# A change to a kernel

A Trainium2 kernel in Tile. Each change is traced through the code before it is run; then its result is given, and at the end why.

## The inputs

The reference program's inputs, by name, type and shape:

~~~text
x: float32 [3125, 256]
src: int32 [103125]
dst: int32 [103125]
edge_type_500: int32 [103125]
L0_gnn_mask_embed: float32 [256]
L0_gnn_Wl: float32 [3, 256, 256]
L0_gnn_Wr: float32 [3, 256, 256]
L0_gnn_b: float32 [3, 256]
L0_gnn_gamma: float32 [3, 256]
L0_gnn_beta: float32 [3, 256]
L0_gnn_rmean: float32 [3, 256]
L0_gnn_rvar: float32 [3, 256]
L0_ffn_gate_w: float32 [256, 16]
L0_ffn_gate_b: float32 [16]
L0_ffn_w1: float32 [16, 256, 512]
L0_ffn_b1: float32 [16, 512]
L0_ffn_w2: float32 [16, 512, 256]
L0_ffn_b2: float32 [16, 256]
L0_ffn_gamma: float32 [256]
L0_ffn_beta: float32 [256]
L1_gnn_relation_emb: float32 [500, 256]
L1_gnn_msg_w: float32 [4, 64, 64]
L1_gnn_msg_b: float32 [4, 64]
L1_gnn_upd_w: float32 [4, 64, 64]
L1_gnn_upd_b: float32 [4, 64]
L1_gnn_gate_w: float32 [1, 256]
L1_gnn_gate_b: float32 [1]
L1_ffn_Wr: float32 [256, 8]
L1_ffn_br: float32 [8]
L1_ffn_ln_g: float32 [8, 256]
L1_ffn_ln_b: float32 [8, 256]
L1_ffn_W1: float32 [8, 256, 1024]
L1_ffn_b1: float32 [8, 1024]
L1_ffn_W2: float32 [8, 1024, 256]
L1_ffn_b2: float32 [8, 256]
~~~

## The kernel

This version passes the check below. Parts that the changes do not touch are left out, as marked.

~~~python
import math
from contextlib import ExitStack
from itertools import islice
import concourse.bass as bass
import concourse.tile as tile
from concourse import mybir
from concourse._compat import with_exitstack
F32 = mybir.dt.float32
BF = mybir.dt.bfloat16
F16 = mybir.dt.float16
I32 = mybir.dt.int32
U32 = mybir.dt.uint32
AF = mybir.ActivationFunctionType
ALU = mybir.AluOpType
AX = mybir.AxisListType
PSUM = bass.MemoryType.PSUM
DRAM = bass.MemoryType.DRAM
P = 128
N = 3125
NB = 25
NP = NB * P
E = 103125
ET = 806
D = 256
KD = D // P
NREL = 500
EPS = 1e-5
TOP = 2
WT = 48
NS = 2 * NB + 2
# ... lines 31 to 37 left out
        lo = max(0, math.floor(ends[0] / P))
        hi = ET if b == NB - 1 else min(ET, math.ceil(ends[1] / P))
        assert hi - lo <= WT
        lo = max(0, min(lo - (WT - (hi - lo)) // 2, ET - WT))
# ... lines 42 to 46 left out
def bcast(ap, n):
    return bass.AP(tensor=ap.tensor, offset=ap.offset, ap=[[0, P], [1, n]])
# ... lines 49 to 58 left out
):
# ... lines 60 to 62 left out
    const = ctx.enter_context(tc.tile_pool(name="const", bufs=1))
    dram = ctx.enter_context(tc.tile_pool(name="dram", bufs=1, space=DRAM))
    iota_n = const.tile([P, P], F32, name="iota_n")
    nc.gpsimd.iota(iota_n, pattern=[[1, P]], base=0, channel_multiplier=0,
                   allow_small_or_imprecise_dtypes=True)
    iota_p = const.tile([P, 1], F32, name="iota_p")
    nc.gpsimd.iota(iota_p, pattern=[[0, 1]], base=0, channel_multiplier=1,
                   allow_small_or_imprecise_dtypes=True)
    ident = const.tile([P, P], F32, name="ident")
    nc.vector.tensor_scalar(ident, iota_n, iota_p, None, op0=ALU.is_equal)
    before = const.tile([P, P], BF, name="before")
    nc.vector.tensor_scalar(before, iota_n, iota_p, None, op0=ALU.is_gt)
    ones = const.tile([P, P], BF, name="ones")
# ... lines 76 to 78 left out
    xs = const.tile([P, NB, D], F32, name="xs")
# ... lines 80 to 92 left out
    def transpose(dst, rows, psum, name, step=1):
        pt = psum.tile([P, KD, P], F32, name=name)
        for k in range(KD):
            cols = rows[:, k * P:(k + 1) * P] if step == 1 else rows[:, k:D:KD]
            nc.tensor.transpose(pt[:, k, :], cols, ident)
        if dst is not None:
            nc.scalar.activation(dst, pt, AF.Copy)
        return pt
# ... lines 101 to 113 left out
    def split(pool, ids, hi, lo, add=0.0):
        for of, op, by, more in ((hi, ALU.logical_shift_right, 7, 0.0),
                                 (lo, ALU.bitwise_and, 127, add)):
            part = pool.tile([P, ET], I32, name="part", bufs=2)
# ... lines 118 to 123 left out
    def one_hot(pool, column, b, name="oh", bufs=8):
        oh = pool.tile([P, P], F32, name=name, bufs=bufs)
# ... lines 126 to 128 left out
    def sum_all(width, fetch, column_of, scale, acc, work, psum, count):
        with tc.For_i(0, count, 1) as i:
# ... lines 131 to 134 left out
            rows = fetch(column)
            d = column(column_of, F32)
            for b in range(NB):
                oh = one_hot(work, d, b)
# ... lines 139 to 145 left out
    def far_ends(pool, dst_f):
        hi_d = pool.tile([P, ET], F32, name="hi_d", bufs=1)
        part = pool.tile([P, ET], I32, name="part", bufs=1)
        nc.vector.tensor_scalar(part, dst_i, 7, None, op0=ALU.logical_shift_right)
# ... lines 150 to 168 left out
    def sum_by_dst(width, fetch, scale, acc, dst_f, work, psum, finish):
# ... lines 170 to 174 left out
        for t in range(ET):
            rows = fetch(lambda a, dtype: a[:, t:t + 1], t)
            for b in buckets_of[t]:
                lo, hi = windows[b]
                if t == lo:
                    sums[b] = psum.tile([P, width], F32, name="ps", bufs=3)
                oh = one_hot(work, dst_f[:, t:t + 1], b)
# ... lines 182 to 185 left out
    def gather(pool, table, width, ids, name, bufs):
        rows = pool.tile([P, width], F32, name=name, bufs=bufs)
        nc.gpsimd.indirect_dma_start(out=rows, out_offset=None, in_=table,
                                     in_offset=bass.IndirectOffsetOnAxis(ap=ids, axis=0))
        return rows
    W = D + 1
    RG = 2
# ... lines 193 to 195 left out
    with tc.tile_pool(name="rel_pre", bufs=1) as pre:
        gw_sb = pre.tile([P, D], F32, name="gate_w")
        nc.sync.dma_start(gw_sb, bcast(g1_gw, D))
        gb_sb = pre.tile([P, 1], F32, name="gate_b")
# ... lines 200 to 213 left out
    stage = graph.enter_context(tc.tile_pool(name="rel_stage", bufs=3))
    next_r = iter(range(ET // RG))
    def fetch_relations(n):
        for i in islice(next_r, n):
            rows = stage.tile([P, RG, W], F32, name="rel_rows")
            for j in range(RG):
                t = i * RG + j
                nc.gpsimd.indirect_dma_start(
                    out=rows[:, j, :], out_offset=None, in_=r_rows,
                    in_offset=bass.IndirectOffsetOnAxis(ap=et_i[:, t:t + 1], axis=0))
# ... lines 224 to 226 left out
    with ExitStack() as block:
        keep = block.enter_context(tc.tile_pool(name="g0_keep", bufs=1))
# ... lines 229 to 236 left out
        work = fast.enter_context(tc.tile_pool(name="g0_work", bufs=2))
# ... lines 238 to 260 left out
        def finish(b, z, layer):
            if layer == 0:
                nc.vector.tensor_copy(raw_dst[:, b:b + 1], z[:, D:])
                deg = work.tile([P, 1], F32, name="deg")
                nc.vector.tensor_scalar(deg, z[:, D:], 1.0, None, op0=ALU.max)
                nc.vector.reciprocal(inv_dst[:, b:b + 1], deg)
            zt = work.tile([P, D], F32, name="zt")
            nc.vector.scalar_tensor_tensor(zt, z[:, :D], inv_dst[:, b:b + 1], own[:, b, :],
                                           op0=ALU.mult, op1=ALU.add)
            if layer < 2:
                nc.vector.scalar_tensor_tensor(h[:, b, :], zt, 0.0, h[:, b, :],
                                               op0=ALU.max, op1=ALU.add)
            else:
                xt = work.tile([P, D], F32, name="xt")
                nc.scalar.dma_start(xt, x[b * P:(b + 1) * P, :])
                nc.vector.tensor_add(zt, zt, h[:, b, :])
                nc.vector.tensor_add(xs[:, b, :], xt, zt)
        with ExitStack() as first:
            one = first.enter_context(tc.tile_pool(name="g0_one", bufs=1))
            edge = first.enter_context(tc.tile_pool(name="g0_edge", bufs=1))
# ... lines 281 to 283 left out
            at = edge.tile([P, ET], F16, name="at")
            cap = edge.tile([P, ET], F16, name="cap")
            with ExitStack() as prep:
                pre = prep.enter_context(tc.tile_pool(name="g0_pre", bufs=1))
                psum = prep.enter_context(tc.tile_pool(name="g0_preps", bufs=2, space=PSUM))
# ... lines 289 to 312 left out
                nc.vector.tensor_mul(gain, gain, bn["gamma"])
                nc.vector.tensor_sub(shift, bn["b"], bn["rmean"])
                nc.vector.tensor_mul(shift, shift, gain)
                nc.vector.tensor_add(shift, shift, bn["beta"])
# ... lines 317 to 327 left out
            WC = WT // 3
            iota_cell = one.tile([P, NB, WT], F16, name="iota_cell")
            nc.gpsimd.iota(iota_cell, pattern=[[1, NB], [0, WT]], base=0, channel_multiplier=0,
                           allow_small_or_imprecise_dtypes=True)
            iota_tile = one.tile([P, NS, WC], F16, name="iota_tile")
            nc.gpsimd.iota(iota_tile, pattern=[[1, NS], [0, WC]], base=0, channel_multiplier=0,
                           allow_small_or_imprecise_dtypes=True)
            iota_0 = one.tile([P, P, 2], F16, name="iota_0")
            nc.gpsimd.iota(iota_0, pattern=[[1, P], [0, 2]], base=0, channel_multiplier=0,
                           allow_small_or_imprecise_dtypes=True)
            iota_1 = one.tile([P, P, 2], F16, name="iota_1")
            nc.gpsimd.iota(iota_1, pattern=[[1, P], [0, 2]], base=1, channel_multiplier=0,
                           allow_small_or_imprecise_dtypes=True)
# ... lines 341 to 349 left out
            steps = first.enter_context(tc.tile_pool(name="g0_steps", bufs=2))
            psum = first.enter_context(tc.tile_pool(name="g0_ps1", bufs=1, space=PSUM))
            def pairs(ids, n, table, name, room):
                oh = steps.tile([P, room // 2, P, 2], BF, name=name)
# ... lines 354 to 359 left out
            def rank(b):
                lo, hi = windows[b]
# ... lines 362 to 366 left out
                prior = psum.tile([P, NB, 4], F32, name="prior")
# ... lines 368 to 388 left out
                over = steps.tile([P, WT], F16, name="over")
                nc.vector.tensor_tensor(over, qi, cap[:, lo:hi], op=ALU.is_ge)
                to = steps.tile([P, WT], F16, name="to")
# ... lines 392 to 395 left out
            def permute(b, slot, to):
                lo, _ = windows[b]
                ends = psum.tile([P, 2, NS], F32, name="ends")
                for t0 in range(0, WT, WC):
                    of = slice(t0, t0 + WC)
                    hit = steps.tile([P, NS, WC], BF, name="hit")
                    nc.vector.tensor_tensor(
                        hit, to[:, None, of].to_broadcast([P, NS, WC]),
                        iota_tile, op=ALU.is_equal)
                    put = steps.tile([P, 2, NS, WC], BF, name="put")
                    for i, ids in enumerate((s1, d1)):
                        nc.vector.tensor_tensor(
                            put[:, i, :, :], hit,
                            ids[:, None, lo + t0:lo + t0 + WC].to_broadcast([P, NS, WC]),
                            op=ALU.mult)
                    oh = pairs(slot[:, of], WC, iota_0, "oh_slot", WC)
                    for t in range(WC):
                        nc.tensor.matmul(ends, oh[:, t // 2, :, t % 2], put[:, :, :, t],
                                         start=t0 + t == 0, stop=t0 + t == WT - 1)
                held = steps.tile([P, 2, NS], F16, name="held")
                nc.scalar.activation(held, ends, AF.Copy)
                return held
            def build(b, held):
                cell = steps.tile([P, NB, P], BF, name="cell", bufs=2)
                for group in (range(0, 8), range(8, 16), range(16, NB)):
                    tiles = [t for sh in group for t in slot_tiles(b, sh)]
                    oh = [pairs(held[:, i, tiles[0]:tiles[-1] + 1], len(tiles), iota_1,
                                f"oh_end{i}", 20) for i in range(2)]
                    for sh0 in range(group[0], group[-1] + 1, 4):
                        n = min(4, NB - sh0)
                        ps = psum.tile([P, 4, P], F32, name="block", bufs=2)
                        for sh in range(sh0, sh0 + n):
                            at_sh = slot_tiles(b, sh)
                            for t in at_sh:
                                u = t - tiles[0]
                                s_oh, d_oh = (o[:, u // 2, :, u % 2] for o in oh)
                                nc.tensor.matmul(ps[:, sh - sh0, :], s_oh, d_oh,
                                                 start=t == at_sh[0], stop=t == at_sh[-1])
                        nc.scalar.activation(cell[:, sh0:sh0 + n, :], ps[:, :n, :], AF.Copy)
# ... lines 435 to 437 left out
            for i in range(NB + 3):
                fetch_relations(8)
                if i < NB:
                    ranked[i] = rank(i)
# ... lines 442 to 445 left out
                if 0 <= i - 3 < NB:
                    z = sums_of(i - 3, built.pop(i - 3), 0, psum)
                    finish(i - 3, z, 0)
        with ExitStack() as later:
            load = later.enter_context(tc.tile_pool(name="g0_load", bufs=4))
            psum = later.enter_context(tc.tile_pool(name="g0_ps2", bufs=2, space=PSUM))
            one = later.enter_context(tc.tile_pool(name="g0_deg", bufs=1))
# ... lines 453 to 455 left out
            row = one.tile([P, 1], F32, name="row")
            nc.vector.tensor_reduce(row, raw_dst, AX.X, ALU.add)
# ... lines 458 to 460 left out
            nc.tensor.matmul(some, row, ones_f, start=True, stop=True)
            nc.vector.tensor_scalar(loops, some, float(ET * P), None, op0=ALU.not_equal)
            deg = one.tile([P, NB], F32, name="deg_src")
            nc.vector.memset(deg, 0.0)
            for layer in (1, 2):
                for b in range(NB):
                    spread(b, layer, psum)
                for b in range(NB):
                    cell = load.tile([P, NB, P], BF, name="cell2")
# ... lines 470 to 472 left out
                    if layer == 1:
                        d = work.tile([P, NB], F32, name="some_src")
                        nc.vector.tensor_reduce(d, cell, AX.X, ALU.add)
                        nc.vector.tensor_add(deg, deg, d)
                    finish(b, z, layer)
# ... lines 478 to 480 left out
        n_slow = nc.values_load(loops[0:1, 0:1], min_val=0, max_val=1)
        with ExitStack() as slow:
            one = slow.enter_context(tc.tile_pool(name="g0_slow", bufs=1))
            work = slow.enter_context(tc.tile_pool(name="g0_slow_work", bufs=3))
            psum = slow.enter_context(tc.tile_pool(name="g0_slow_ps", bufs=2, space=PSUM))
            dst_f = one.tile([P, ET], F32, name="dst_f0")
            table = dram.tile([NP, D], F32, name="h_rows")
            table_v = table.rearrange("(b p) d -> p b d", p=P)
            acc = one.tile([P, NB, D], F32, name="acc")
            deg = one.tile([P, 2, NB], F32, name="degs")
            with tc.For_i(0, n_slow, 1):
                nc.sync.dma_start(h, x.rearrange("(b p) d -> p b d", p=P))
                layernorm(one, lambda b: h[:, b, :], lambda b: h[:, b, :], "ln1b")
                nc.sync.dma_start(h[0:1, 0, :], bass.AP(tensor=g0_mask.tensor,
# ... lines 495 to 498 left out
                for name, ids in (("d", dst_i), ("s", src_i)):
                    ends.append([one.tile([P, ET], F32, name=f"{part}_{name}")
                                 for part in ("hi", "lo")])
                    split(one, ids, *ends[-1])
                nc.vector.memset(deg, 0.0)
                with tc.For_i(0, ET, 1) as i:
                    for e in range(2):
                        oh = []
                        for part, n in zip(ends[e], (NB, P)):
                            c = work.tile([P, 1], F32, name="end_column", bufs=4)
                            nc.vector.tensor_copy(c, part[:, bass.ds(i, 1)])
                            oh.append(work.tile([P, n], F32, name=f"oh_{n}"))
                            nc.vector.tensor_scalar(oh[-1], iota_n[:, :n], c, None,
                                                    op0=ALU.is_equal)
                        ps = psum.tile([P, NB], F32, name="ps_deg")
                        nc.tensor.matmul(ps, oh[1], oh[0], start=True, stop=True)
# ... lines 515 to 519 left out
                for layer in range(3):
                    nc.sync.dma_start(table_v, h)
                    nc.vector.memset(acc, 0.0)
                    sum_all(D, lambda column: gather(work, table, D, column(src_i, I32), "rows", 3),
                            dst_f, None, acc, work, psum, ET)
                    for b in range(NB):
                        mean = work.tile([P, D], F32, name="mean")
                        nc.vector.tensor_scalar(mean, acc[:, b, :], inv_dst[:, b:b + 1], None,
                                                op0=ALU.mult)
                        z = psum.tile([P, D], F32, name="ps", bufs=3)
                        for half, rows in enumerate((mean, h[:, b, :])):
                            rT = work.tile([P, KD, P], F32, name="rT")
                            transpose(rT, rows, psum, "pt")
                            for k in range(KD):
                                nc.tensor.matmul(z, rT[:, k, :],
                                                 ww[:, layer, k, half * D:(half + 1) * D],
                                                 start=half == k == 0, stop=half == k == 1)
                        zt = work.tile([P, D], F32, name="zt")
                        nc.vector.tensor_add(zt, z, shift[:, layer * D:(layer + 1) * D])
                        if layer < 2:
                            nc.vector.tensor_scalar(zt, zt, 0.0, None, op0=ALU.max)
                        nc.vector.tensor_add(h[:, b, :], zt, h[:, b, :])
# ... lines 542 to 733 stand in the diff
                nc.vector.tensor_add(xs[:, b, :], xs[:, b, :], beta)
                nc.vector.tensor_add(xs[:, b, :], xs[:, b, :], xl[:, b, :])
    h_rows = dram.tile([NP, W], F32, name="hc_rows")
    with ExitStack() as block:
        keep = block.enter_context(tc.tile_pool(name="g1_keep", bufs=1))
        h = keep.tile([P, NB, D], F32, name="hc")
        acc = keep.tile([P, NB, W], F32, name="accc")
        dst_f = keep.tile([P, ET], F32, name="dst_f")
        nc.vector.tensor_copy(dst_f, dst_i)
        km = keep.tile([P, KD, D], F32, name="km")
        ku = keep.tile([P, KD, D], F32, name="ku")
        mb = keep.tile([P, D], F32, name="mb")
        nc.sync.dma_start(mb, bcast(g1_mb, D))
        ub = keep.tile([P, D], F32, name="ub")
        nc.sync.dma_start(ub, bcast(g1_ub, D))
        with ExitStack() as prep:
            pre = prep.enter_context(tc.tile_pool(name="g1_pre", bufs=1))
            blades = [[(0, 1), (1, 1), (2, 1), (3, -1)],
                      [(1, 1), (0, 1), (3, -1), (2, 1)],
                      [(2, 1), (3, 1), (0, 1), (1, -1)],
                      [(3, 1), (2, 1), (1, 1), (0, 1)]]
            for kern, w, name in ((km, g1_mwt, "mw"), (ku, g1_uwt, "uw")):
                w_sb = pre.tile([P, 4, 64], F32, name=name)
                for half in range(2):
                    nc.sync.dma_start(w_sb[half * 64:(half + 1) * 64, :, :],
                                      w.rearrange("i ci co -> ci i co"))
                for bo in range(4):
                    for bi in range(4):
                        i, sign = blades[bo][bi]
                        k, half = divmod(bi, 2)
                        rows = slice(half * 64, (half + 1) * 64)
                        nc.vector.tensor_scalar(kern[rows, k, bo * 64:(bo + 1) * 64],
                                                w_sb[rows, i, :], float(sign), None, op0=ALU.mult)
            layernorm(pre, lambda b: xs[:, b, :], lambda b: h[:, b, :], "ln4")
            for b in range(NB):
                hs = pre.tile([P, W], F32, name="hs", bufs=4)
                nc.vector.tensor_scalar(hs[:, :D], h[:, b, :], rs_src[:, b:b + 1], None,
                                        op0=ALU.mult)
                nc.vector.tensor_copy(hs[:, D:W], rs_src[:, b:b + 1])
                nc.sync.dma_start(h_rows[b * P:(b + 1) * P, :], hs)
        with ExitStack() as run:
            work = run.enter_context(tc.tile_pool(name="g1_work", bufs=3))
            psum = run.enter_context(tc.tile_pool(name="g1_ps", bufs=2, space=PSUM))
            RC = 3
            held = {}
            def fetch(column, t=None):
                hg = gather(work, h_rows, W, column(src_i, I32), "hg", 16)
                if t is None:
                    rg = gather(work, r_rows, W, column(et_i, I32), "rg", 2)
                else:
                    if t % (RC * RG) == 0:
                        held[0] = work.tile([P, RC, RG, W], F32, name="rg_seq")
# ... lines 786 to 791 left out
            def finish(b, ps):
                g = work.tile([P, W], F32, name="g")
                nc.vector.scalar_tensor_tensor(g, ps, rs_dst[:, b:b + 1], acc[:, b, :],
                                               op0=ALU.mult, op1=ALU.add)
                gT = work.tile([P, KD, P], F32, name="gT")
                transpose(gT, g, psum, "pt")
                pa = psum.tile([P, D], F32, name="pa")
                for k in range(KD):
                    nc.tensor.matmul(pa, gT[:, k, :], km[:, k, :], start=k == 0, stop=k == KD - 1)
                u = work.tile([P, D], F32, name="u")
                nc.vector.scalar_tensor_tensor(u, mb, g[:, D:W], h[:, b, :],
                                               op0=ALU.mult, op1=ALU.add)
                nc.vector.tensor_add(u, pa, u)
                uT = work.tile([P, KD, P], F32, name="uT")
                transpose(uT, u, psum, "pt")
                po = psum.tile([P, D], F32, name="pa")
                for k in range(KD):
                    nc.tensor.matmul(po, uT[:, k, :], ku[:, k, :], start=k == 0, stop=k == KD - 1)
                o = work.tile([P, D], F32, name="o")
                nc.vector.tensor_add(o, po, ub)
                x_v = xs[:, b, :].rearrange("p (c k) -> p k c", k=4)
                nc.vector.tensor_add(x_v, x_v, o.rearrange("p (k c) -> p k c", k=4))
            sum_by_dst(W, fetch, rs_dst, acc, dst_f, work, psum, finish)
    graph.close()
    with ExitStack() as block:
# ... lines 817 to 833 stand in the diff
    "L0_gnn_rmean", "L0_gnn_rvar",
    "L0_ffn_gate_w", "L0_ffn_gate_b", "L0_ffn_w1", "L0_ffn_b1", "L0_ffn_w2", "L0_ffn_b2",
    "L0_ffn_gamma", "L0_ffn_beta",
    "L1_gnn_relation_emb", "L1_gnn_msg_w", "L1_gnn_msg_b", "L1_gnn_upd_w", "L1_gnn_upd_b",
    "L1_gnn_gate_w", "L1_gnn_gate_b",
    "L1_ffn_Wr", "L1_ffn_br", "L1_ffn_ln_g", "L1_ffn_ln_b", "L1_ffn_W1", "L1_ffn_b1",
    "L1_ffn_W2", "L1_ffn_b2",
]
def _laid_out(name, a):
    import numpy as np
    a = np.asarray(a)
    if name == "x":
        a = np.concatenate([a, np.zeros((NP - N, D), a.dtype)])
    elif name in ("src", "dst", "edge_type_500"):
        fill = 0 if name == "edge_type_500" else NP - 1
        a = np.concatenate([a, np.full(ET * P - E, fill, a.dtype)]).reshape(ET, P).T
    elif name in ("L1_gnn_msg_w", "L1_gnn_upd_w"):
        a = a.transpose(0, 2, 1)
    return np.ascontiguousarray(a)
def kernel(**inputs):
    import concourse.bacc as _bacc
# ... lines 855 to 857 left out
    for name in _INS:
        a = _laid_out(name, inputs[name])
        arrays[f"in_{name}_dram"] = a
        args.append(nc.dram_tensor(f"in_{name}_dram", a.shape, mybir.dt.from_np(a.dtype),
                                   kind="ExternalInput").ap())
    args.append(nc.dram_tensor("out_0_dram", (N, D), F32, kind="ExternalOutput").ap())
# ... lines 864 to 867 left out
~~~

## The check

Each version is built for the chip and then run in the instruction-level simulator with its race detector on. The run must end, and the outputs must be finite and agree with the reference within bounds. A version can fail by a data race, a semaphore race, a deadlock, NaN or inf, wrong values, a read of memory that it has not written, or a refusal by the build. The simulator fills memory that was never written with NaN and refuses most reads of bytes that still belong to an earlier tile. Tile gives a tile its slot at its first write; tiles of one tag take their slots in the order in which the code first writes them, while other ready work may be reordered; a deadlock over slots is found when the kernel is built.

## Change 1, to the kernel above

~~~diff
--- before.py
+++ after.py
@@ -542,192 +542,250 @@
                         if layer == 2:
                             nc.sync.dma_start(zt, x[b * P:(b + 1) * P, :])
                             nc.vector.tensor_add(xs[:, b, :], zt, h[:, b, :])
-    def moe(tag, n_exp, hidden, gw, gb, w1, b1, w2, b2, act, ln, rows_of, finish, outer):
-        nt = (NP * TOP + n_exp * (P - 1)) // P
+    TS = 2 * P
+    def moe(tag, n_exp, hidden, gw, gb, w1, b1, w2, b2, act, ln, rows_of, x_rows, total):
+        nt = (NP * TOP + n_exp * (TS - 1)) // TS
+        nq = nt * TS // P
         nj = hidden // P
-        slots_x = dram.tile([nt * P, D], F32, name=f"{tag}_slots_x")
-        slots_y = dram.tile([nt * P, D], F32, name=f"{tag}_slots_y")
-        keep = outer.enter_context(tc.tile_pool(name=f"{tag}_keep", bufs=1))
-        slot_i = keep.tile([P, NB, TOP], I32, name="slot_i")
-        wt = keep.tile([P, NB, TOP], F32, name="wt")
-        w_row = keep.tile([P, nt], I32, name="w_row")
-        oh = keep.tile([n_exp, nt], F32, name="oh")
-        b2_sb = keep.tile([n_exp, D], F32, name="b2_sb")
-        nc.scalar.dma_start(b2_sb, b2)
-        b1_t = keep.tile([P, nj, nt], F32, name="b1_t")
-        if ln is not None:
-            ln_t = keep.tile([P, 2, KD, nt], F32, name="ln_t")
-        with ExitStack() as route:
-            one = route.enter_context(tc.tile_pool(name=f"{tag}_one", bufs=1))
-            work = route.enter_context(tc.tile_pool(name=f"{tag}_rwork", bufs=3))
-            psum = route.enter_context(tc.tile_pool(name=f"{tag}_rps", bufs=2, space=PSUM))
-            zero = one.tile([P, D * 8], F32, name="zero")
-            nc.gpsimd.memset(zero, 0.0)
-            fills = []
-            for t in range(0, nt, 8):
-                m = min(8, nt - t)
-                fills.append(nc.scalar.dma_start(
-                    slots_x[t * P:(t + m) * P, :].rearrange("(p m) d -> p (m d)", m=m),
-                    zero[:, :m * D]))
-            gw_sb = one.tile([P, KD, n_exp], F32, name="gw_sb")
-            nc.sync.dma_start(gw_sb, gw.rearrange("(k p) e -> p k e", p=P))
-            gb_sb = one.tile([P, n_exp], F32, name="gb_sb")
-            nc.sync.dma_start(gb_sb, bcast(gb, n_exp))
-            b1_sb = one.tile([n_exp, hidden], F32, name="b1_sb")
-            nc.sync.dma_start(b1_sb, b1)
+        with ExitStack() as block:
+            keep = block.enter_context(tc.tile_pool(name=f"{tag}_keep", bufs=1))
+            tok_g = keep.tile([P, nq], I32, name="tok_g")
+            tok_s = keep.tile([P, nq], I32, name="tok_s")
+            wt_q = keep.tile([P, nq], F32, name="wt_q")
+            exp_i = keep.tile([1, nt], I32, name="exp_i")
+            oh = keep.tile([3 * 32, nt], BF, name="oh")
+            b2_sb = keep.tile([3 * 32, D], BF, name="b2_sb")
+            b1_t = keep.tile([P, nj, nt], F32, name="b1_t")
             if ln is not None:
-                ln_sb = one.tile([n_exp, 2, D], F32, name="ln_sb")
-                for i in range(2):
-                    nc.sync.dma_start(ln_sb[:, i, :], ln[i])
-            logits = one.tile([P, NB, n_exp], F32, name="logits")
-            top_v = one.tile([P, NB, 8], F32, name="top_v")
-            top_i = one.tile([P, NB, 8], U32, name="top_i")
-            for b in range(NB):
-                rT = work.tile([P, KD, P], F32, name="rT")
-                transpose(rT, rows_of(b)[0], psum, "pt")
-                pl = psum.tile([P, n_exp], F32, name="pl")
-                for k in range(KD):
-                    nc.tensor.matmul(pl, rT[:, k, :], gw_sb[:, k, :], start=k == 0,
-                                     stop=k == KD - 1)
-                nc.vector.tensor_add(logits[:, b, :], pl, gb_sb)
-                nc.vector.max(top_v[:, b, :], logits[:, b, :])
-                nc.vector.max_index(top_i[:, b, :], top_v[:, b, :], logits[:, b, :])
-            gap = one.tile([P, NB], F32, name="gap")
-            nc.vector.tensor_sub(gap, top_v[:, :, 0], top_v[:, :, 1])
-            nc.scalar.activation(wt[:, :, 0], gap, AF.Sigmoid)
-            nc.scalar.activation(wt[:, :, 1], gap, AF.Sigmoid, scale=-1.0)
-            top_f = one.tile([P, NB, TOP], F32, name="top_f")
-            nc.vector.tensor_copy(top_f, top_i[:, :, :TOP])
-            chose = [one.tile([P, NB, n_exp], F32, name=f"chose{c}") for c in range(TOP)]
-            for c in range(TOP):
-                nc.vector.tensor_tensor(
-                    chose[c], top_f[:, :, c:c + 1].to_broadcast([P, NB, n_exp]),
-                    iota_n[:, None, :n_exp].to_broadcast([P, NB, n_exp]), op=ALU.is_equal)
-            either = one.tile([P, NB, n_exp], BF, name="either")
-            nc.vector.tensor_add(either, chose[0], chose[1])
-            rank = psum.tile([P, NB, n_exp], F32, name="rank", bufs=1)
-            nc.tensor.matmul(rank, before, either, start=True, stop=True)
-            total = psum.tile([P, NB, n_exp], F32, name="total", bufs=1)
-            nc.tensor.matmul(total, ones, either, start=True, stop=True)
-            pos = one.tile([P, NB + 1, n_exp], F32, name="pos")
-            nc.vector.memset(pos[:, 0, :], 0.0)
-            for b in range(NB):
-                nc.vector.tensor_add(pos[:, b + 1, :], total[:, b, :], pos[:, b, :])
-            tiles_i = one.tile([P, n_exp], I32, name="tiles_i")
-            nc.vector.tensor_scalar(tiles_i, pos[:, NB, :], float(P - 1), None, op0=ALU.add)
-            nc.vector.tensor_scalar(tiles_i, tiles_i, 7, None, op0=ALU.logical_shift_right)
-            tiles = one.tile([P, n_exp], F32, name="tiles")
-            nc.vector.tensor_copy(tiles, tiles_i)
-            end = one.tile([P, n_exp], F32, name="end")
-            nc.vector.tensor_copy(end[:, 0:1], tiles[:, 0:1])
-            for e in range(1, n_exp):
-                nc.vector.tensor_add(end[:, e:e + 1], end[:, e - 1:e], tiles[:, e:e + 1])
-            start = one.tile([P, n_exp], F32, name="start")
-            nc.vector.tensor_sub(start, end, tiles)
-            nc.vector.tensor_scalar(start, start, float(P), None, op0=ALU.mult)
-            at = one.tile([P, NB, n_exp], F32, name="at")
-            nc.vector.tensor_add(at, rank, pos[:, :NB, :])
-            nc.vector.tensor_tensor(at, at, start[:, None, :].to_broadcast([P, NB, n_exp]),
-                                    op=ALU.add)
-            slot_f = one.tile([P, NB, TOP], F32, name="slot_f")
-            for c in range(TOP):
-                nc.vector.tensor_mul(chose[c], chose[c], at)
-                nc.vector.tensor_reduce(slot_f[:, :, c], chose[c], AX.X, ALU.add)
-            nc.vector.tensor_copy(slot_i, slot_f)
-            for b in range(NB):
+                ln_t = keep.tile([P, 2, KD, nt], F32, name="ln_t")
+            with ExitStack() as route:
+                one = route.enter_context(tc.tile_pool(name=f"{tag}_one", bufs=1))
+                work = route.enter_context(tc.tile_pool(name=f"{tag}_rwork", bufs=3))
+                psum = route.enter_context(tc.tile_pool(name=f"{tag}_rps", bufs=2, space=PSUM))
+                gw_sb = one.tile([P, KD, n_exp], F32, name="gw_sb")
+                nc.sync.dma_start(gw_sb, gw.rearrange("(k p) e -> p k e", p=P))
+                gb_sb = one.tile([P, n_exp], F32, name="gb_sb")
+                nc.sync.dma_start(gb_sb, bcast(gb, n_exp))
+                b1_sb = one.tile([n_exp, hidden], F32, name="b1_sb")
+                nc.sync.dma_start(b1_sb, b1)
+                if ln is not None:
+                    ln_sb = one.tile([n_exp, 2, D], F32, name="ln_sb")
+                    for i in range(2):
+                        nc.sync.dma_start(ln_sb[:, i, :], ln[i])
+                b2_f = one.tile([3 * 32, D], F32, name="b2_f")
+                b2_p = one.tile([3 * 32, D], BF, name="b2_p")
+                nc.gpsimd.memset(b2_f, 0.0)
+                for i in range(3):
+                    nc.sync.dma_start(b2_f[32 * i:32 * i + n_exp, :], b2)
+                for i in range(3):
+                    of = slice(32 * i, 32 * (i + 1))
+                    nc.vector.tensor_copy(b2_p, b2_f)
+                    nc.vector.tensor_copy(b2_sb[of, :], b2_p[of, :])
+                    if i < 2:
+                        nc.vector.tensor_sub(b2_f, b2_f, b2_p)
+                logits = one.tile([P, NB, n_exp], F32, name="logits")
+                top_v = one.tile([P, NB, 8], F32, name="top_v")
+                top_i = one.tile([P, NB, 8], U32, name="top_i")
+                for b in range(NB):
+                    rT = work.tile([P, KD, P], F32, name="rT")
+                    transpose(rT, rows_of(b), psum, "pt")
+                    pl = psum.tile([P, n_exp], F32, name="pl")
+                    for k in range(KD):
+                        nc.tensor.matmul(pl, rT[:, k, :], gw_sb[:, k, :], start=k == 0,
+                                         stop=k == KD - 1)
+                    nc.vector.tensor_add(logits[:, b, :], pl, gb_sb)
+                    nc.vector.max(top_v[:, b, :], logits[:, b, :])
+                    nc.vector.max_index(top_i[:, b, :], top_v[:, b, :], logits[:, b, :])
+                wt = one.tile([P, TOP, NB], F32, name="wt")
+                gap = one.tile([P, NB], F32, name="gap")
+                nc.vector.tensor_sub(gap, top_v[:, :, 0], top_v[:, :, 1])
+                nc.scalar.activation(wt[:, 0, :], gap, AF.Sigmoid)
+                nc.scalar.activation(wt[:, 1, :], gap, AF.Sigmoid, scale=-1.0)
+                top_f = one.tile([P, NB, TOP], F32, name="top_f")
+                nc.vector.tensor_copy(top_f, top_i[:, :, :TOP])
+                chose = [one.tile([P, NB, n_exp], F32, name=f"chose{c}") for c in range(TOP)]
                 for c in range(TOP):
-                    st = nc.gpsimd.indirect_dma_start(
-                        out=slots_x, in_=rows_of(b)[1], in_offset=None,
-                        out_offset=bass.IndirectOffsetOnAxis(ap=slot_i[:, b, c:c + 1], axis=0))
-                    if b or c:
-                        tc.declare_no_dep(st.ins, group=f"{tag}_scatter", reason="other rows")
-                    tc.add_to_no_dep_group(f"{tag}_scatter", st.ins)
-            done = one.tile([P, nt, n_exp], F32, name="done")
-            nc.vector.tensor_tensor(done, end[:, None, :].to_broadcast([P, nt, n_exp]),
-                                    iota_n[:, :nt, None].to_broadcast([P, nt, n_exp]),
-                                    op=ALU.is_le)
-            exp_t = one.tile([P, nt], F32, name="exp_t")
-            nc.vector.tensor_reduce(exp_t, done, AX.X, ALU.add)
-            nc.vector.tensor_scalar(exp_t, exp_t, float(n_exp - 1), None, op0=ALU.min)
-            w_f = one.tile([P, nt], F32, name="w_f")
-            nc.vector.tensor_scalar(w_f, exp_t, float(P), iota_p, op0=ALU.mult, op1=ALU.add)
-            nc.vector.tensor_copy(w_row, w_f)
-            nc.vector.tensor_scalar(oh, exp_t[:n_exp, :], iota_p[:n_exp, :], None,
-                                    op0=ALU.is_equal)
-            for j in range(nj):
-                pb = psum.tile([P, nt], F32, name="pl")
-                nc.tensor.matmul(pb, b1_sb[:, j:hidden:nj], oh, start=True, stop=True)
-                nc.scalar.activation(b1_t[:, j, :], pb, AF.Copy)
-            if ln is not None:
-                for i in range(2):
+                    nc.vector.tensor_tensor(
+                        chose[c], top_f[:, :, c:c + 1].to_broadcast([P, NB, n_exp]),
+                        iota_n[:, None, :n_exp].to_broadcast([P, NB, n_exp]), op=ALU.is_equal)
+                either = one.tile([P, NB, n_exp], BF, name="either")
+                nc.vector.tensor_add(either, chose[0], chose[1])
+                rank = psum.tile([P, NB, n_exp], F32, name="rank", bufs=1)
+                nc.tensor.matmul(rank, before, either, start=True, stop=True)
+                n_of = psum.tile([P, NB, n_exp], F32, name="n_of", bufs=1)
+                nc.tensor.matmul(n_of, ones, either, start=True, stop=True)
+                pos = one.tile([P, NB + 1, n_exp], F32, name="pos")
+                nc.vector.memset(pos[:, 0, :], 0.0)
+                for b in range(NB):
+                    nc.vector.tensor_add(pos[:, b + 1, :], n_of[:, b, :], pos[:, b, :])
+                tiles_i = one.tile([P, n_exp], I32, name="tiles_i")
+                nc.vector.tensor_scalar(tiles_i, pos[:, NB, :], float(TS - 1), None, op0=ALU.add)
+                nc.vector.tensor_scalar(tiles_i, tiles_i, 8, None, op0=ALU.logical_shift_right)
+                tiles = one.tile([P, n_exp], F32, name="tiles")
+                nc.vector.tensor_copy(tiles, tiles_i)
+                end = one.tile([P, n_exp], F32, name="end")
+                nc.vector.tensor_copy(end[:, 0:1], tiles[:, 0:1])
+                for e in range(1, n_exp):
+                    nc.vector.tensor_add(end[:, e:e + 1], end[:, e - 1:e], tiles[:, e:e + 1])
+                start = one.tile([P, n_exp], F32, name="start")
+                nc.vector.tensor_sub(start, end, tiles)
+                nc.vector.tensor_scalar(start, start, float(TS), None, op0=ALU.mult)
+                at = one.tile([P, NB, n_exp], F32, name="at")
+                nc.vector.tensor_add(at, rank, pos[:, :NB, :])
+                nc.vector.tensor_tensor(at, at, start[:, None, :].to_broadcast([P, NB, n_exp]),
+                                        op=ALU.add)
+                slot_f = one.tile([P, TOP, NB], F32, name="slot_f")
+                for c in range(TOP):
+                    nc.vector.tensor_mul(chose[c], chose[c], at)
+                    nc.vector.tensor_reduce(slot_f[:, c, :], chose[c], AX.X, ALU.add)
+                slot_i = one.tile([P, TOP, NB], I32, name="slot_i")
+                nc.vector.tensor_copy(slot_i, slot_f)
+                part = one.tile([P, TOP, NB], I32, name="part")
+                slot_hi = one.tile([P, TOP, NB], F32, name="slot_hi")
+                slot_lo = one.tile([P, TOP, NB], F32, name="slot_lo")
+                for of, op, by in ((slot_hi, ALU.logical_shift_right, 7),
+                                   (slot_lo, ALU.bitwise_and, 127)):
+                    nc.vector.tensor_scalar(part, slot_i, by, None, op0=op)
+                    nc.vector.tensor_copy(of, part)
+                token = one.tile([P, NB], F32, name="token")
+                nc.gpsimd.iota(token, pattern=[[P, NB]], base=1, channel_multiplier=1,
+                               allow_small_or_imprecise_dtypes=True)
+                pq = psum.tile([P, 2, nq], F32, name="pq", bufs=1)
+                for c in range(TOP):
+                    all_of = [P, NB, nq]
+                    hit = one.tile(all_of, F32, name="hit")
+                    nc.vector.tensor_tensor(
+                        hit, slot_hi[:, c, :, None].to_broadcast(all_of),
+                        iota_n[:, None, :nq].to_broadcast(all_of), op=ALU.is_equal)
+                    put = one.tile([P, NB, 2, nq], F32, name="put")
+                    for i, what in enumerate((token, wt[:, c, :])):
+                        nc.vector.tensor_tensor(put[:, :, i, :], hit,
+                                                what[:, :, None].to_broadcast(all_of),
+                                                op=ALU.mult)
+                    for b in range(NB):
+                        lo = work.tile([P, P], F32, name="oh_lo")
+                        nc.vector.tensor_scalar(lo, iota_n, slot_lo[:, c, b:b + 1], None,
+                                                op0=ALU.is_equal)
+                        nc.tensor.matmul(pq, lo, put[:, b, :, :], start=c == b == 0,
+                                         stop=c == TOP - 1 and b == NB - 1)
+                nc.vector.tensor_scalar(tok_g, pq[:, 0, :], -1.0, 0.0, op0=ALU.add, op1=ALU.max)
+                none = one.tile([P, nq], F32, name="none")
+                spare = one.tile([P, 1], F32, name="spare")
+                nc.vector.tensor_scalar(spare, iota_p, float(NP + 1), None, op0=ALU.add)
+                nc.vector.tensor_scalar(none, pq[:, 0, :], 0.0, spare, op0=ALU.is_equal,
+                                        op1=ALU.mult)
+                nc.vector.scalar_tensor_tensor(tok_s, pq[:, 0, :], -1.0, none, op0=ALU.add,
+                                               op1=ALU.add)
+                nc.vector.tensor_copy(wt_q, pq[:, 1, :])
+                done = one.tile([P, nt, n_exp], F32, name="done")
+                nc.vector.tensor_tensor(done, end[:, None, :].to_broadcast([P, nt, n_exp]),
+                                        iota_n[:, :nt, None].to_broadcast([P, nt, n_exp]),
+                                        op=ALU.is_le)
+                exp_t = one.tile([P, nt], F32, name="exp_t")
+                nc.vector.tensor_reduce(exp_t, done, AX.X, ALU.add)
+                nc.vector.tensor_scalar(exp_t, exp_t, float(n_exp - 1), None, op0=ALU.min)
+                nc.vector.tensor_copy(exp_i, exp_t[0:1, :])
+                row_i = one.tile([3 * 32, 1], I32, name="row_i")
+                nc.vector.tensor_copy(row_i, iota_p[:3 * 32, :])
+                nc.vector.tensor_scalar(row_i, row_i, 31, None, op0=ALU.bitwise_and)
+                row = one.tile([3 * 32, 1], F32, name="row")
+                nc.vector.tensor_copy(row, row_i)
+                nc.vector.tensor_scalar(oh, exp_t[:3 * 32, :], row, None, op0=ALU.is_equal)
+                oh_f = one.tile([n_exp, nt], F32, name="oh_f")
+                nc.vector.tensor_copy(oh_f, oh[:n_exp, :])
+                for j in range(nj):
+                    pb = psum.tile([P, nt], F32, name="pl")
+                    nc.tensor.matmul(pb, b1_sb[:, j * P:(j + 1) * P], oh_f, start=True, stop=True)
+                    nc.scalar.activation(b1_t[:, j, :], pb, AF.Copy)
+                if ln is not None:
+                    for i in range(2):
+                        for k in range(KD):
+                            pb = psum.tile([P, nt], F32, name="pl")
+                            nc.tensor.matmul(pb, ln_sb[:, i, k:D:KD], oh_f, start=True, stop=True)
+                            nc.scalar.activation(ln_t[:, i, k, :], pb, AF.Copy)
+            with ExitStack() as run:
+                wpool = run.enter_context(tc.tile_pool(name=f"{tag}_w", bufs=3))
+                work = run.enter_context(tc.tile_pool(name=f"{tag}_work", bufs=3))
+                psum = run.enter_context(tc.tile_pool(name=f"{tag}_ps", bufs=2, space=PSUM))
+                for t in range(nt):
+                    e = nc.sync.value_load(exp_i[0:1, t:t + 1], min_val=0, max_val=n_exp - 1)
+                    w1_t = wpool.tile([P, 1, KD, hidden], F32, name="w1_t")
+                    nc.sync.dma_start(w1_t, w1[bass.ds(e, 1), :, :].rearrange(
+                        "e (p k) f -> p e k f", k=KD))
+                    w2_t = wpool.tile([P, 1, nj, D], F32, name="w2_t")
+                    nc.sync.dma_start(w2_t, w2[bass.ds(e, 1), :, :].rearrange(
+                        "e (j p) d -> p e j d", p=P))
+                    pt = psum.tile([P, KD, TS], F32, name="pt")
+                    for half in range(TS // P):
+                        q = t * (TS // P) + half
+                        xt = gather(work, x_rows, D, tok_g[:, q:q + 1], "xt", 6)
+                        for k in range(KD):
+                            nc.tensor.transpose(pt[:, k, half * P:(half + 1) * P],
+                                                xt[:, k:D:KD], ident)
+                    xT = work.tile([P, KD, TS], F32, name="xT")
                     for k in range(KD):
-                        pb = psum.tile([P, nt], F32, name="pl")
-                        nc.tensor.matmul(pb, ln_sb[:, i, k:D:KD], oh, start=True, stop=True)
-                        nc.scalar.activation(ln_t[:, i, k, :], pb, AF.Copy)
-        w1_rows = w1.rearrange("e (p k) f -> (e p) (k f)", k=KD)
-        w2_rows = w2.rearrange("e (p j) d -> (e p) (j d)", j=nj)
-        with ExitStack() as run:
-            wpool = run.enter_context(tc.tile_pool(name=f"{tag}_w", bufs=3))
-            work = run.enter_context(tc.tile_pool(name=f"{tag}_work", bufs=3))
-            psum = run.enter_context(tc.tile_pool(name=f"{tag}_ps", bufs=2, space=PSUM))
-            for t in range(nt):
-                w1_t = gather(wpool, w1_rows, KD * hidden, w_row[:, t:t + 1], "w1_t", 3)
-                w2_t = gather(wpool, w2_rows, nj * D, w_row[:, t:t + 1], "w2_t", 3)
-                w1_v = w1_t.rearrange("p (k f) -> p k f", k=KD)
-                xt = work.tile([P, D], F32, name="xt")
-                nc.sync.dma_start(xt, slots_x[t * P:(t + 1) * P, :])
-                xT = work.tile([P, KD, P], F32, name="xT")
-                if ln is None:
-                    transpose(xT, xt, psum, "pt", step=KD)
-                else:
-                    pt = transpose(None, xt, psum, "pt", step=KD)
-                    for k in range(KD):
-                        nc.vector.tensor_scalar(xT[:, k, :], pt[:, k, :],
-                                                ln_t[:, 0, k, t:t + 1], ln_t[:, 1, k, t:t + 1],
-                                                op0=ALU.mult, op1=ALU.add)
-                hid = work.tile([P, nj, P], F32, name="hid")
-                for j0 in range(0, nj, 4):
-                    ph = psum.tile([P, 4, P], F32, name="ph")
-                    for j in range(j0, j0 + 4):
-                        for k in range(KD):
-                            nc.tensor.matmul(ph[:, j - j0, :], w1_v[:, k, j:hidden:nj],
-                                             xT[:, k, :], start=k == 0, stop=k == KD - 1)
-                    for j in range(j0, j0 + 4):
-                        if act == AF.Relu and j % 2:
-                            nc.vector.tensor_scalar(hid[:, j, :], ph[:, j - j0, :],
-                                                    b1_t[:, j, t:t + 1], 0.0,
-                                                    op0=ALU.add, op1=ALU.max)
+                        if ln is None:
+                            nc.vector.tensor_copy(xT[:, k, :], pt[:, k, :])
                         else:
-                            nc.scalar.activation(hid[:, j, :], ph[:, j - j0, :], act,
-                                                 bias=b1_t[:, j, t:t + 1])
-                py = psum.tile([P, D], F32, name="py")
-                nc.tensor.matmul(py, oh[:, t:t + 1].to_broadcast([n_exp, P]), b2_sb, start=True, stop=False)
-                for j in range(nj):
-                    nc.tensor.matmul(py, hid[:, j, :], w2_t[:, j * D:(j + 1) * D], start=False,
-                                     stop=j == nj - 1)
-                y = work.tile([P, D], F32, name="y")
-                nc.vector.tensor_copy(y, py)
-                nc.sync.dma_start(slots_y[t * P:(t + 1) * P, :], y)
-            for b in range(NB):
-                ys = [gather(work, slots_y, D, slot_i[:, b, c:c + 1], f"got{c}", 4)
-                      for c in range(TOP)]
-                finish(b, wt[:, b, :], ys)
+                            nc.vector.tensor_scalar(xT[:, k, :], pt[:, k, :],
+                                                    ln_t[:, 0, k, t:t + 1], ln_t[:, 1, k, t:t + 1],
+                                                    op0=ALU.mult, op1=ALU.add)
+                    hid = work.tile([P, nj, TS], F32, name="hid")
+                    for j0 in range(0, nj, 2):
+                        ph = psum.tile([P, 2, TS], F32, name="ph", bufs=3)
+                        for j in range(j0, j0 + 2):
+                            for k in range(KD):
+                                nc.tensor.matmul(ph[:, j - j0, :],
+                                                 w1_t[:, 0, k, j * P:(j + 1) * P], xT[:, k, :],
+                                                 start=k == 0, stop=k == KD - 1)
+                        for j in range(j0, j0 + 2):
+                            if act == AF.Relu and j % 2:
+                                nc.vector.tensor_scalar(hid[:, j, :], ph[:, j - j0, :],
+                                                        b1_t[:, j, t:t + 1], 0.0,
+                                                        op0=ALU.add, op1=ALU.max)
+                            else:
+                                nc.scalar.activation(hid[:, j, :], ph[:, j - j0, :], act,
+                                                     bias=b1_t[:, j, t:t + 1])
+                    for half in range(TS // P):
+                        q = t * (TS // P) + half
+                        of = slice(half * P, (half + 1) * P)
+                        py = psum.tile([P, D], F32, name="py")
+                        nc.tensor.matmul(py, oh[:, t:t + 1].to_broadcast([3 * 32, P]), b2_sb,
+                                         start=True, stop=False)
+                        for j in range(nj):
+                            nc.tensor.matmul(py, hid[:, j, of], w2_t[:, 0, j, :], start=False,
+                                             stop=j == nj - 1)
+                        y = work.tile([P, D], F32, name="y", bufs=4)
+                        nc.vector.tensor_scalar(y, py, wt_q[:, q:q + 1], None, op0=ALU.mult)
+                        st = nc.gpsimd.indirect_dma_start(
+                            out=total, in_=y, in_offset=None,
+                            out_offset=bass.IndirectOffsetOnAxis(ap=tok_s[:, q:q + 1], axis=0),
+                            compute_op=ALU.add)
+                        if half:
+                            tc.declare_no_dep(st.ins, group=f"{tag}_add{t}", reason="other rows")
+                        tc.add_to_no_dep_group(f"{tag}_add{t}", st.ins)
+    def bucket_rows(table, b, n=1):
+        return table[b * P:(b + n) * P, :].rearrange("(b p) d -> p b d", p=P)
     with ExitStack() as block:
         keep = block.enter_context(tc.tile_pool(name="f0_tokens", bufs=1))
         xl = keep.tile([P, NB, D], F32, name="xl")
         gamma = keep.tile([P, D], F32, name="gamma")
-        nc.sync.dma_start(gamma, bcast(f0_gamma, D))
+        nc.scalar.dma_start(gamma, bcast(f0_gamma, D))
         beta = keep.tile([P, D], F32, name="beta")
-        nc.sync.dma_start(beta, bcast(f0_beta, D))
+        nc.scalar.dma_start(beta, bcast(f0_beta, D))
+        x_rows = dram.tile([NP, D], F32, name="f0_x")
+        total = dram.tile([NP + P, D], F32, name="f0_total")
         with tc.tile_pool(name="f0_ln", bufs=1) as pre:
             layernorm(pre, lambda b: xs[:, b, :], lambda b: xl[:, b, :], "ln2")
-        def add_experts(b, wt, ys):
-            for c in range(TOP):
-                nc.vector.scalar_tensor_tensor(xl[:, b, :], ys[c], wt[:, c:c + 1], xl[:, b, :],
-                                               op0=ALU.mult, op1=ALU.add)
+            for b in range(0, NB, 5):
+                for table in (x_rows, total):
+                    nc.sync.dma_start(bucket_rows(table, b, 5), xl[:, b:b + 5, :])
+            nc.sync.dma_start(total[NP:NP + P, :], xl[:, 0, :])
         moe("f0", 16, 512, f0_gw, f0_gb, f0_w1, f0_b1, f0_w2, f0_b2, AF.Relu, None,
-            lambda b: (xl[:, b, :], xl[:, b, :]), add_experts, block)
+            lambda b: xl[:, b, :], x_rows, total)
         with tc.tile_pool(name="f0_end", bufs=1) as post:
+            for b in range(0, NB, 5):
+                nc.sync.dma_start(xl[:, b:b + 5, :], bucket_rows(total, b, 5))
             layernorm(post, lambda b: xl[:, b, :], lambda b: xl[:, b, :], "ln3")
             for b in range(NB):
                 nc.vector.tensor_mul(xl[:, b, :], xl[:, b, :], gamma)
@@ -817,17 +875,19 @@
         keep = block.enter_context(tc.tile_pool(name="f1_tokens", bufs=1))
         xl = keep.tile([P, NB, D], F32, name="xl2")
         xn = keep.tile([P, NB, D], F32, name="xn")
+        x_rows = dram.tile([NP, D], F32, name="f1_x")
+        total = dram.tile([NP + P, D], F32, name="f1_total")
         with tc.tile_pool(name="f1_ln", bufs=1) as pre:
+            for b in range(0, NB, 5):
+                nc.sync.dma_start(bucket_rows(total, b, 5), xs[:, b:b + 5, :])
+            nc.sync.dma_start(total[NP:NP + P, :], xs[:, 0, :])
             layernorm(pre, lambda b: xs[:, b, :], lambda b: xl[:, b, :], "ln5")
             layernorm(pre, lambda b: xl[:, b, :], lambda b: xn[:, b, :], "ln6")
-        def give(b, wt, ys):
-            for c in range(TOP):
-                nc.vector.scalar_tensor_tensor(xs[:, b, :], ys[c], wt[:, c:c + 1], xs[:, b, :],
-                                               op0=ALU.mult, op1=ALU.add)
-            n = min(P, N - b * P)
-            nc.sync.dma_start(out[b * P:b * P + n, :], xs[:n, b, :])
+            for b in range(0, NB, 5):
+                nc.sync.dma_start(bucket_rows(x_rows, b, 5), xn[:, b:b + 5, :])
         moe("f1", 8, 1024, f1_wr, f1_br, f1_w1, f1_b1, f1_w2, f1_b2, AF.Gelu, (f1_lng, f1_lnb),
-            lambda b: (xl[:, b, :], xn[:, b, :]), give, block)
+            lambda b: xl[:, b, :], x_rows, total)
+        nc.sync.dma_start(out, total[:N, :])
 _INS = [
     "x", "src", "dst", "edge_type_500",
     "L0_gnn_mask_embed", "L0_gnn_Wl", "L0_gnn_Wr", "L0_gnn_b", "L0_gnn_gamma", "L0_gnn_beta",
~~~

### Trace

1. The diff, hunk by hunk.
- Hunk 1, `moe`: slot tiles grow to `TS = 256`; `slots_x`, `slots_y`, `zero` and the fills go. New tiles are `tok_g`, `tok_s`, `wt_q`, `exp_i`, BF `oh`/`b2_sb` on 96 partitions, PSUM `pq`, wider `pt`, and `ph` with bufs=3. Weights come by `value_load` plus a dynamic DMA. Tokens are gathered from `x_rows`, and results are scatter-added into `total` with no-dep groups `add{t}`.
- Hunk 1 tail, f0: `x_rows` [NP, D] and `total` [NP+P, D] are seeded from `xl`; `xl` is reloaded from `total` before ln3.
- Hunk 2, f1: `total` is seeded from `xs`, `x_rows` from `xn`; `out` is copied from `total[:N, :]`.

2. Counts. f0: nt = (6400 + 16·255)//256 = 10480//256 = 40, nq = 80, nj = 4. f1: (6400 + 8·255)//256 = 32, nq = 64, nj = 8. All counts sum to 6400 = 25·256, so the sum of ceil(n_e/256) is at most floor(10480/256) = 40, and 32 for f1. `iota_n[:, None, :nq]` needs 80 ≤ 128. The shift 8 matches `TS - 1`.

3. PSUM in route: `pt` 1 KiB ×2, `pl` ×2, `rank` 1600 B, `n_of`, `pq` 2·80·4 = 640 B gives 2+2+1+1+1 = 7 banks. In run: `pt` 2·256·4 = 2048 B ×2, `ph` 2048 B ×3, `py` ×2 gives 7 banks of 8. Every matmul output stays inside one bank.

4. SBUF. The f0 route adds `put` 25·2·80·4 = 16000 B and `hit` 8000 B and drops `zero` 8192 B. In the f1 run: `w1_t` 8 KiB ×3, `w2_t` 8 KiB ×3, `hid` 8 KiB ×3, `xT` 2 KiB ×3, `xt` 6 KiB, `y` 4 KiB, about 88 KiB, plus `xs`, `xl2`, `xn` at 75 KiB. That is 163 KiB; the constants are left out, and the growth over the passing version is about 13 KiB. In f0, lines left out decide which graph pools are live, so no total can be formed.

5. `pq`. The slot is hi·128 + lo, with q = hi. `matmul(pq, lo, put[:, b, :, :], start=c == b == 0, ...)` starts only on the first of 50 matmuls. Slots are unique, so `pq[m, 0, q]` is token+1 (`base=1`, b·128+p+1, at most 3200, exact in fp32) or 0. `hit` and `put` at c = 1 take the single slot after c = 0's matmuls have read it; those readers need nothing from c = 1, so no cycle forms.

6. Indices. For an empty slot, `tok_g` = max(−1, 0) = 0. `none` = NP+1+p, and `tok_s` = −1 + NP+1+p = NP+p ≤ 3327, inside 3328 rows. A full slot gives the token in both. Each DVE instruction reads one PSUM tensor. `wt_q` is 0 on empty slots, so a finite y·0 is added to spare rows, which `total[NP:NP + P, :]` seeds with finite data.

7. Bias split. i = 0 stores bf16(b2) in rows 0–31, then subtracts on all partitions; i = 1 stores the first residual in rows 32–63; i = 2 stores the second in 64–95. The memset makes unused rows 0. `row` = p & 31 marks expert e at e, 32+e and 64+e, so the K = 96 matmul sums the three pieces in fp32 PSUM. Both operands are BF, and the slices start at 0, 32 and 64 on both sides. The group then continues with fp32 matmuls, `start=False`, on columns whose bits the first matmul set.

8. Layouts. `w1` is read as "(p k)", and `xt[:, k:D:KD]` puts feature 2p+k on partition p, as does `ln_sb[:, i, k:D:KD]`. The hidden unit is now j·128+p in `w1_t[..., j * P:(j + 1) * P]`, in `b1_sb[:, j * P:(j + 1) * P]` and in `w2` "(j p)". All three agree.

9. Groups in `ph`. j0 finishes k = 0, 1 before j0+1 starts, so the second start clears bits of a closed group and leaves its data. The four fp32 transposes into `pt` do not accumulate and together cover the tile. `ph` is read by ScalarE (even j) and DVE (odd j) in one bank; the builder serialises same-bank pairs of two engines within a tensor, and no declaration removes that edge.

10. `value_load(exp_i[0:1, t:t + 1])`: `exp_i` is written from `exp_t`, clamped to n_exp−1. There are 40, then 32 loads on the sync engine. Each feeds two DMAs limited by 3 weight slots. Whether the register allocator keeps many loads live is builder behaviour; the Trainium skill does not say.

11. Scatter-add within one DMA. The Trainium skill, DMA: Bandwidth & Descriptors, requires unique destination indices within one DMA. A column q belongs to one expert, its tokens are distinct, and spare rows NP+p differ per partition. That closes.

12. Can the two halves of one t hit the same row? `if half: tc.declare_no_dep(..., group=f"{tag}_add{t}")` removes the edge between half 1 and half 0. Real tokens within one expert's tile are distinct across halves. Spare rows are not: `spare` depends on p only, not on q. Take an expert whose last tile holds r < 128 tokens: half 0 sends partitions r..127 to rows NP+r..NP+127, and half 1 sends all partitions to NP..NP+127. The rows overlap.

13. Does this occur? In f0, 40·256 − 6400 = 3840 slots are empty across 40 tiles. If every tile had at most 128 empties confined to half 1, at least 30 tiles would need them, yet only 16 experts have a partial tile, holding at most 16·128 = 2048 such empties. So some tile has empties in half 0, and then its half 1 is wholly empty. In f1, 1792 empties exceed 8·128 = 1024, with the same result. The overlap is certain for any input.

14. Does anything else order the pair? The two `y` tiles are different slots of four, so half 1's DMA waits only for its own `y`. The same page says that DMAs on one queue are not ordered, and that an accumulating DMA reads and later writes with nothing holding the bytes. Two read-modify-writes of the spare rows are unordered. The value added is 0 and the rows are never output, so numbers stay right, but the accesses race.

15. Remaining places. Across t the group names differ, so tile t's scatters wait on earlier ones through `total`. The reload of `xl` and the copy to `out` follow the tracked writes. In f1, `xs` is only read.

16. Weighing. Values, space and initialisation close. The forecast fault is the unordered pair of scatter-adds on rows NP+p within one t, certain on every input in f0. A build refusal over registers or the dynamic DMA would come earlier, but no printed line shows it. A pass would need the detector to accept the declaration without comparing rows. The forecast is a data race.

Verdict before the run: it fails with a data race (chance of passing: 35 in 100).

### Result

The version failed with a data race.

~~~text
RaceCondition: Single-core race (core 0)
READ(f0_total_18811) without proper synchronization with prior op WRITE(f0_total_18811) that updates DMASW2_49 to 1648, but this READ only waited on DMASW2_49 >= 1632. Both are SDMA packets (numbered per (queue, engine) ring, over the whole run, in the order their producers registered them): prior is packet #815 on SWDGE queue 0 (qPoolDynamic) engine 3; current is packet #817 on SWDGE queue 0 (qPoolDynamic) engine 3: same ring (engine 3), but no packet from #815 up to (not including) #817 carries DMB, and a bit on the later packet itself orders nothing before it. Remedy: DMB on the earlier pac [cut]
Prior Instruction I-19597 :  PL DMACopy wait:S[DVE_49]>=2255 out=[dt.float32@f0_total_18811_set:[[256, 3328], [1, 256]]] in=[dt.float32@y_19593_set:[[256, 128], [1, 256]], dt.int32@tok_s_18936_set:[[80, 128], [1, 1]], R[Pool_last_index_19595]] queue=qPoolDynamic mode=Copy oob_is_err=True cce_op=AluOpType.add single_packet=False ant_dge_precooked=False  update:S[DMASW2_49]+=16
Current Instruction I-19608 :  PL DMACopy wait:S[DVE_49]>=2256 out=[dt.float32@f0_total_18811_set:[[256, 3328], [1, 256]]] in=[dt.float32@y_19604_set:[[256, 128], [1, 256]], dt.int32@tok_s_18936_set+1:[[80, 128], [1, 1]], R[Pool_last_index_19606]] queue=qPoolDynamic mode=Copy oob_is_err=True cce_op=AluOpType.add single_packet=False ant_dge_precooked=False  update:S[DMASW4_49]+=16
~~~

## Trying a fix

Steps 12 to 14 found this fault. I-19597 and I-19608 read `tok_s` at offsets 0 and +1: the halves of t = 0, packets #815 and #817 on engine 3. The remedy is cut. Separate spare rows per half make "other rows" true and keep the overlap.

~~~diff
--- before.py
+++ after.py
@@ -672,7 +672,9 @@
                 none = one.tile([P, nq], F32, name="none")
                 spare = one.tile([P, 1], F32, name="spare")
-                nc.vector.tensor_scalar(spare, iota_p, float(NP + 1), None, op0=ALU.add)
-                nc.vector.tensor_scalar(none, pq[:, 0, :], 0.0, spare, op0=ALU.is_equal,
-                                        op1=ALU.mult)
+                for half in range(TS // P):
+                    nc.vector.tensor_scalar(spare, iota_p, float(NP + half * P + 1), None,
+                                            op0=ALU.add)
+                    nc.vector.tensor_scalar(none[:, half:nq:2], pq[:, 0, half:nq:2], 0.0, spare,
+                                            op0=ALU.is_equal, op1=ALU.mult)
                 nc.vector.scalar_tensor_tensor(tok_s, pq[:, 0, :], -1.0, none, op0=ALU.add,
                                                op1=ALU.add)
@@ -775,5 +777,5 @@
         nc.scalar.dma_start(beta, bcast(f0_beta, D))
         x_rows = dram.tile([NP, D], F32, name="f0_x")
-        total = dram.tile([NP + P, D], F32, name="f0_total")
+        total = dram.tile([NP + TS, D], F32, name="f0_total")
         with tc.tile_pool(name="f0_ln", bufs=1) as pre:
             layernorm(pre, lambda b: xs[:, b, :], lambda b: xl[:, b, :], "ln2")
@@ -781,5 +783,5 @@
                 for table in (x_rows, total):
                     nc.sync.dma_start(bucket_rows(table, b, 5), xl[:, b:b + 5, :])
-            nc.sync.dma_start(total[NP:NP + P, :], xl[:, 0, :])
+            nc.sync.dma_start(bucket_rows(total, NB, 2), xl[:, 0:2, :])
         moe("f0", 16, 512, f0_gw, f0_gb, f0_w1, f0_b1, f0_w2, f0_b2, AF.Relu, None,
             lambda b: xl[:, b, :], x_rows, total)
@@ -877,9 +879,9 @@
         xn = keep.tile([P, NB, D], F32, name="xn")
         x_rows = dram.tile([NP, D], F32, name="f1_x")
-        total = dram.tile([NP + P, D], F32, name="f1_total")
+        total = dram.tile([NP + TS, D], F32, name="f1_total")
         with tc.tile_pool(name="f1_ln", bufs=1) as pre:
             for b in range(0, NB, 5):
                 nc.sync.dma_start(bucket_rows(total, b, 5), xs[:, b:b + 5, :])
-            nc.sync.dma_start(total[NP:NP + P, :], xs[:, 0, :])
+            nc.sync.dma_start(bucket_rows(total, NB, 2), xs[:, 0:2, :])
             layernorm(pre, lambda b: xs[:, b, :], lambda b: xl[:, b, :], "ln5")
             layernorm(pre, lambda b: xl[:, b, :], lambda b: xn[:, b, :], "ln6")
~~~

Even columns now use spare rows NP to NP+127, odd columns NP+128 to NP+255, so the halves of one t share no row; tiles t keep their tracked order. The largest index, 3455, lies inside 3456 seeded rows, in both f0 and f1. The risks are a detector that takes the whole table as accessed, and a later tile that waits for only one of the two adds. The kernel's old scatters passed with the same declarations, which weighs for a pass. Chance of passing: 73 in 100.

The patched version passed the check.

The run shows no race in either block once the spare rows are separate. The failing run stopped at `f0_total`, so the race in f1 rests on steps 12 to 14 and was not reported. The patched version was not run on a chip. The patch cures the fault and keeps the halves' overlap, at the price of 128 more rows per `total`. "with the same declarations" is false: the old scatters shared one group, under `if b or c`, and had no `compute_op`.

## Why change 1 failed

The deciding rule comes from the Trainium skill, DMA: Bandwidth & Descriptors: within one queue of one DMA engine a read is not ordered after an earlier write, and nothing holds the bytes between an accumulating DMA's read and its write. Before the change every token's slot was its own row of `slots_x`, and nothing was scattered for an empty slot. A chip could lose only an added zero on rows never output, so the checker alone objects (not run).

The trace in hindsight. Step 12 decided it, by testing the reason "other rows" against `spare`, which has no term in q; steps 13 and 14 made the overlap certain and unordered. Step 9 is false in "read by ScalarE (even j) and DVE (odd j)": `act == AF.Relu and j % 2` makes that split in f0 only, and f1 with `AF.Gelu` reads every j on ScalarE. Step 4 rested on left-out lines for f0's space, and step 10 on unknown register allocation; the run reached the simulator, so the build accepted both. Step 4 also miscounts the growth as "about 13 KiB": the f1 run pools took 77 KiB in the passing version, 8 KiB of it for `got0` and `got1`, so 88 KiB is 11 KiB more. Step 5 is false for `hit`, which the `tensor_tensor` multiplies read; only `put` is read by the matmuls. Step 16's doubt is settled: the detector reported the pair despite the declaration, and accepted the declaration in the patched version, where the rows differ. The trace named no second fault, and the patched version showed none.

To carry over. When a change declares two DMAs on one table independent, at least one of them writes it and nothing else orders them, check the row of every slot, padding included: a spare row formed from the partition alone is the same row in both DMAs wherever both pad that partition.
